# A change to a kernel

A Trainium2 kernel in raw Bass. Each change is traced through the code before it is run; then its result is given, and at the end why.

## The inputs

From the reference program:

~~~python
kernel_name = 'mk_flamingo_gated_d4_seqx_r4_97f1f4'
~~~

The reference program's inputs, by name, type and shape:

~~~text
x: float32 [2, 1024, 256]
ctx_1024: float32 [2, 77, 256]
mask_Bx1x1xS2_fk0: float32 [2, 1, 1, 77]
mask_BxS2_bf1: bool [2, 77]
mask_BxS2_bk0: bool [2, 77]
g_xattn: float32 [4]
g_ffn: float32 [4]
L0_xattn_Wq: float32 [256, 256]
L0_xattn_bq: float32 [256]
L0_xattn_Wk: float32 [256, 256]
L0_xattn_bk: float32 [256]
L0_xattn_Wv: float32 [256, 256]
L0_xattn_bv: float32 [256]
L0_xattn_Wo: float32 [256, 256]
L0_xattn_bo: float32 [256]
L0_ffn_routing_token: float32 [256]
L0_ffn_light_gamma: float32 [256]
L0_ffn_light_w1: float32 [256, 128]
L0_ffn_light_b1: float32 [128]
L0_ffn_light_w2: float32 [128, 256]
L0_ffn_light_b2: float32 [256]
L0_ffn_heavy_gamma: float32 [256]
L0_ffn_heavy_w1: float32 [256, 1024]
L0_ffn_heavy_b1: float32 [1024]
L0_ffn_heavy_w2: float32 [1024, 256]
L0_ffn_heavy_b2: float32 [256]
L1_xattn_g_x: float32 [256]
L1_xattn_b_x: float32 [256]
L1_xattn_g_l: float32 [256]
L1_xattn_b_l: float32 [256]
L1_xattn_Wq: float32 [256, 1024]
L1_xattn_Wkv: float32 [256, 2048]
L1_xattn_Wout: float32 [1024, 256]
L1_xattn_g_o: float32 [256]
L1_xattn_b_o: float32 [256]
L1_ffn_w1: float32 [1024, 256]
L1_ffn_conv_w: float32 [1024, 1, 3]
L1_ffn_conv_b: float32 [1024]
L1_ffn_w2: float32 [256, 1024]
L2_xattn_Wq: float32 [256, 256]
L2_xattn_bq: float32 [256]
L2_xattn_Wk: float32 [256, 256]
L2_xattn_bk: float32 [256]
L2_xattn_Wv: float32 [256, 256]
L2_xattn_bv: float32 [256]
L2_xattn_Wo: float32 [256, 256]
L2_xattn_bo: float32 [256]
L2_ffn_wg: float32 [8, 256]
L2_ffn_bg: float32 [8]
L2_ffn_Wgate: float32 [8, 1024, 256]
L2_ffn_Wup: float32 [8, 1024, 256]
L2_ffn_Wdown: float32 [8, 256, 1024]
L3_xattn_ln_x_g: float32 [256]
L3_xattn_ln_x_b: float32 [256]
L3_xattn_ln_l_g: float32 [256]
L3_xattn_ln_l_b: float32 [256]
L3_xattn_q_gamma: float32 [64]
L3_xattn_k_gamma: float32 [64]
L3_xattn_W_q: float32 [256, 256]
L3_xattn_W_kv: float32 [256, 512]
L3_xattn_W_out: float32 [256, 256]
L3_xattn_b_out: float32 [256]
L3_ffn_ln1_w: float32 [256]
L3_ffn_ln1_b: float32 [256]
L3_ffn_w_qkv: float32 [256, 768]
L3_ffn_w_proj: float32 [256, 256]
L3_ffn_ln2_w: float32 [256]
L3_ffn_ln2_b: float32 [256]
L3_ffn_gate_w: float32 [256, 8]
L3_ffn_gate_b: float32 [8]
L3_ffn_w1: float32 [8, 256, 1024]
L3_ffn_w2: float32 [8, 1024, 256]
~~~

## The kernel

This version passes the check below. Parts that the changes do not touch are left out, as marked.

~~~python
from collections import deque
from contextlib import ExitStack
import concourse.bass as bass
from concourse import mybir
import numpy as np
P = 128
B, S, D = 2, 1024, 256
TOK = B * S
KD = D // P
NT = S // P
TT = TOK // P
CH = 512
NC = TOK // CH
CT = CH // P
# ... lines 15 to 22 left out
EPS = 1e-5
# ... lines 24 to 31 left out
    def add(self, ins):
        self.n += 1
        ins.then_inc(self.sem, 1)
    def wait(self, passed=None):
        if passed is None:
            self.eng.wait_ge(self.sem, self.base + self.n)
        else:
            pause(self.eng, self.sem, self.base + self.n, passed)
# ... lines 40 to 48 left out
class Consts:
    def __init__(self, nc):
        self.nc, self.taken = nc, []
    def semaphore(self, name):
# ... lines 53 to 72 left out
def setup(nc, ctx, io):
    c = Consts(nc)
    def sb(name, shape, dt=F32):
        return ctx.enter_context(nc.sbuf_tensor(name, shape, dt))
# ... lines 77 to 89 left out
    for top in (1, 2):
        io[f"slots_in{top}"] = nc.dram_tensor(f"slots_in{top}", (slot_units(top) * P, ROW), F32, kind="Internal").ap()
    io["rows_out"] = nc.dram_tensor("rows_out", (2 * TOK + slot_units(2) * P, D), F32, kind="Internal").ap()
# ... lines 93 to 122 left out
def norm_stats(nc, dve, step, x, stats, mv, n, parts=P):
# ... lines 124 to 128 left out
def norm_apply(nc, dve, step, out, x, mv, rstd, std, n, parts=P):
# ... lines 130 to 135 left out
def plan_cross(units):
    events = []
    rings, slots = deque((4 + i, None) for i in range(3)), deque((i, None) for i in range(4))
    acts = dves = 0
    def job(kind, *at, pool=rings):
        nonlocal acts
        bank, freed = pool.popleft()
        acts += 1
        events.append(("job", bank, freed, acts, kind, *at))
        pool.append((bank, ("act", acts)))
    def maxima(u, step):
        nonlocal dves
        (a, freed_a), (b, freed_b) = rings.popleft(), rings.popleft()
        events.append(("max", (a, b), (freed_a, freed_b), u, step))
        rings.extend([(a, ("dve", dves + 1)), (b, ("dve", dves + 2))])
        dves += 2
# ... lines 152 to 215 left out
def cross16(nc, c, name, x_in, w, gate, ctx_t, mask=None, to_clear=()):
# ... lines 217 to 224 left out
    with ExitStack() as ctx:
        def sb(n, shape, dt=F32):
            return ctx.enter_context(nc.sbuf_tensor(f"{name}_{n}", shape, dt))
        slots = ctx.enter_context(nc.psum_tensor(f"{name}_slots", [P, 4, 512], F32))
        ring = ctx.enter_context(nc.psum_tensor(f"{name}_ring", [P, 3, 512], F32))
        pv = ctx.enter_context(nc.psum_tensor(f"{name}_pv", [P, CH], F32))
# ... lines 231 to 235 left out
        size, lean, power = sb("size", [P, NC, CT]), sb("lean", [P, NC, CT]), sb("power", [P, CT])
# ... lines 237 to 243 left out
        W = sb("W", [P, 4, 4, P])
# ... lines 245 to 261 left out
        def _(sp):
# ... lines 263 to 268 left out
            if mask is not None:
                sp.dma_start(mask_in[:], mask.rearrange("b n -> (b n)").unsqueeze(0)).then_inc(s["mask_loaded"], 16)
# ... lines 271 to 273 left out
            sp.dma_start(bv[:], w["bv"].unsqueeze(0)).then_inc(s["v_loaded"], 16)
# ... lines 275 to 280 left out
            for rows, spare in to_clear:
                sp.wait_ge(s["out_added"], CT)
                sp.dma_start(rows[:, 0:D].rearrange("(n p) d -> p n d", p=P),
                             c.zeros[:].unsqueeze(1).broadcast_to([P, rows.shape[0] // P, D])).then_inc(c.cleared, 16)
                sp.dma_start(rows[:, D:], spare).then_inc(c.cleared, 16)
        @block.gpsimd
        def _(pool):
# ... lines 288 to 294 left out
            pool.memset(W[:], 0.0).then_inc(s["W_set"], 1)
# ... lines 296 to 312 left out
            def scale(u):
# ... lines 314 to 328 left out
        def _(pe):
# ... lines 330 to 353 left out
            def project(out, u):
                n, q = divmod(u, QUADS)
                pe.wait_ge(s["q_loaded"], 16)
                pe.wait_ge(s["job_done"], done_by("xt", n, KD - 1))
# ... lines 358 to 360 left out
            def maxima(banks, u, step):
                n, q = divmod(u, QUADS)
                b = n // 2
                if step == 0:
                    pe.wait_ge(s["keys_low"], 1)
                    pe.wait_ge(s["low_ready"], u + 1)
                for t in range(4):
                    for e in range(2):
                        j = 2 * step + e
                        rows = slice(32 * j, 32 * j + 32)
                        last = nc.tensor.matmul(bank_of(banks[e])[:, t * P:t * P + SC], Qb[u % QS][rows, t * P:(t + 1) * P], Kb[rows, q, b * SC:b * SC + SC],
                                                start=True, stop=True, tile_position=(32 * j, 0))
                last.then_inc(s["max_psum"], 1)
# ... lines 374 to 442 left out
        def _(act):
            def normalise(n):
                act.wait_ge(s["size_ready"], n + 1)
                if n >= 2:
                    act.wait_ge(s["job_psum"], done_by("xt", n - 2, KD - 1))
# ... lines 448 to 476 left out
            def keep_sums(u):
# ... lines 478 to 480 left out
                nc.scalar.activation(raw[u % 2][:], pv[:], ACT.Copy).then_inc(s["raw_ready"], 1)
# ... lines 482 to 491 left out
        def _(dve):
# ... lines 493 to 508 left out
            def maxima(banks, seen, u, st):
                if seen == 1:
                    dve.wait_ge(s["W_set"], 1)
                dve.wait_ge(s["max_psum"], seen)
                for e in range(2):
                    j = 2 * st + e
                    nc.vector.tensor_reduce(W[:, u % 4, :, 32 * j + 16:32 * j + 17], bank_of(banks[e]).rearrange("p (t n) -> p t n", t=4)[:, :, 0:SC],
                                            AX.X, ALU.max).then_inc(s["bank_done"], 1)
                if st == 1:
                    dve.wait_ge(s["bank_done"], e_done[u])
                    dve.sem_inc(s["mx_ready"], 1)
# ... lines 520 to 525 left out
            def divide(part, u):
# ... lines 527 to 536 left out
                nc.vector.transpose(rsum[:], inv[:].unsqueeze(2).broadcast_to([P, CH // 32, 32])).then_inc(s["rsum_ready"], 1)
# ... lines 538 to 563 left out
def plan_self(units, steps):
    events = []
# ... lines 566 to 569 left out
    def job(kind, *at, pool=rings):
        nonlocal acts
        bank, freed = pool.popleft()
        acts += 1
        events.append(("job", bank, freed, acts, kind, *at))
        pool.append((bank, ("act", acts)))
    def maxima(u, ks):
        nonlocal dves
        for k in ks:
            (a, freed_a), (b, freed_b) = rings.popleft(), rings.popleft()
            events.append(("max", (a, b), (freed_a, freed_b), dves, u, k))
            rings.extend([(a, ("dve", dves + 1)), (b, ("dve", dves + 2))])
            dves += 2
# ... lines 583 to 666 left out
def self16(nc, c, name, w, ln):
# ... lines 668 to 678 left out
    with ExitStack() as ctx:
        def sb(n, shape, dt=F32):
            return ctx.enter_context(nc.sbuf_tensor(f"{name}_{n}", shape, dt))
        slots = ctx.enter_context(nc.psum_tensor(f"{name}_slots", [P, 4, 512], F32))
        ring = ctx.enter_context(nc.psum_tensor(f"{name}_ring", [P, 3, 512], F32))
        pv = ctx.enter_context(nc.psum_tensor(f"{name}_pv", [P, CH], F32))
# ... lines 685 to 690 left out
        power = sb("power", [P, CT])
# ... lines 692 to 698 left out
        W = sb("W", [P, 2, 4, P])
# ... lines 700 to 714 left out
        def _(sp):
            sp.dma_start(lnw[:], ln).then_inc(s["ln_loaded"], 16)
# ... lines 717 to 722 left out
        def _(pool):
            step = Tally(pool, s["pool_step"])
            step.add(pool.memset(power[:], -0.5))
            pool.memset(W[:], 0.0).then_inc(s["rows_set"], 1)
            step.wait()
            def norm(n):
# ... lines 729 to 737 left out
                if n >= 2:
                    pool.wait_ge(s["size_ready"], n + 1)
                    pool.wait_ge(s["job_done"], done_by("xt", n - 2, KD - 1))
# ... lines 741 to 778 left out
            def scale(u):
# ... lines 780 to 794 left out
        def _(pe):
# ... lines 796 to 803 left out
            def project(kind, out, g, lo, wide):
                b, q = divmod(g, QUADS)
                pe.wait_ge(s["q_loaded" if kind == "q" else "k_loaded"], 16)
                pe.wait_ge(s["job_done"], done_by("xt", 2 * b + lo // CH, KD - 1))
# ... lines 808 to 811 left out
            def project_values(out, b, t, n):
                pe.wait_ge(s["v_loaded"], 16)
                pe.wait_ge(s["job_done"], done_by("xt", 2 * b + t // CT, KD - 1))
# ... lines 815 to 819 left out
            def maxima(banks, u, k):
                b, g, h = parts_of(u)
                pe.wait_ge(s["low_ready"], max(low_at["q", g, h], low_at["k", g, k % 2]))
                at, keys = h * CH + k // 4 * P, slice(k % 2 * CH, k % 2 * CH + CH)
                for e in range(2):
                    j = 2 * (k // 2 % 2) + e
                    rows = slice(32 * j, 32 * j + 32)
                    last = nc.tensor.matmul(bank_of(banks[e]), Qb[g % 2][rows, at:at + P], Kb[g % 2][rows, keys], start=True, stop=True, tile_position=(32 * j, 0))
                last.then_inc(s["max_psum"], 1)
# ... lines 829 to 901 left out
        def _(act):
# ... lines 903 to 907 left out
            def evacuate(ps, m, kind, at):
                act.wait_ge(s["job_psum"], m)
                if kind == "xt":
                    n, k = at
                    if n == 0 and k == 0:
                        act.wait_ge(s["ln_loaded"], 16)
# ... lines 914 to 935 left out
            def keep_sums(u):
# ... lines 937 to 939 left out
                nc.scalar.activation(raw[u % 2][:], pv[:], ACT.Copy).then_inc(s["raw_ready"], 1)
# ... lines 941 to 950 left out
        def _(dve):
            step, div = Tally(dve, s["dve_step"]), Tally(dve, s["div_step"])
            def norm(n):
# ... lines 954 to 958 left out
                for t in range(CT):
                    ins = nc.vector.bn_aggr(mv[:, n, t, :], stats[:, t, :])
# ... lines 961 to 964 left out
            def maxima(banks, seen, k):
                dve.wait_ge(s["max_psum"], seen)
                for e in range(2):
                    col = k // 4 * 4 + 2 * (k // 2 % 2) + e
                    nc.vector.tensor_reduce(halves[:, k % 2, col:col + 1], bank_of(banks[e]), AX.X, ALU.max).then_inc(s["bank_done"], 1)
            def turn(out, dves, u):
# ... lines 971 to 975 left out
                nc.vector.tensor_tensor(W[:, u % 2, :, :].rearrange("p t (j d) -> p t j d", d=32)[:, :, :, 16],
# ... lines 977 to 984 left out
            def divide(part, u):
                r = raw[u % 2]
                if part == 0:
# ... lines 988 to 995 left out
                nc.vector.transpose(rsum[:], inv[:].unsqueeze(2).broadcast_to([P, CH // 32, 32])).then_inc(s["rsum_ready"], 1)
# ... lines 997 to 1004 left out
            for e in plan:
                if e[0] == "norm":
                    norm(e[1])
                elif e[0] == "max":
                    seen += 1
                    maxima(e[1], seen, e[5])
                elif e[0] == "turn":
                    turn(bank_of(e[1]), e[3], e[4])
                elif e[0] == "part":
                    divide(*e[1:])
                elif e[0] in ("out", "late"):
                    outs += 1
                    add_out(bank_of(e[1]), e[3], outs, *e[4:])
def plan64(pairs, rms):
# ... lines 1019 to 1025 stand in the diff
        nonlocal slot
        events.append((kind, slot, *at))
        slot += 1
    def maxima(n):
        nonlocal ring, n_max, n_turn
        for at, k, after in waiting[:n]:
            events.append(("max", ring, at, k, n_max))
            ring, n_max = ring + 2, n_max + 1
            if after is not None:
                events.append(("tops", n_turn, at, *after))
# ... lines 1036 to 1041 stand in the diff
        del ready[:n]
    def sums(at, h):
        nonlocal ring
        events.append(("sums", ring, at, h))
        ring += 1
    def steps(at, ts, after):
        ks = [k for t in ts for k in (2 * t, 2 * t + 1)] + [2 * NT + t // 4 for t in ts[::4]]
        return [(at, k, after if k == ks[-1] else None) for k in ks]
# ... lines 1050 to 1076 stand in the diff
        for h in range(2):
            last = (at, 0) if h else (at - 1, 1)
# ... lines 1079 to 1089 stand in the diff
                    sums(*last)
                if rms and h == 0 and g == 2 and more:
                    events.append(("low", None, at + 1))
                if h == 0 and more:
                    for kind in jobs.get((g, 0), ()):
                        job(kind, at + 1)
                        if g == 0 and left > 0:
                            maxima(1)
                            left -= 1
                if g == 0:
# ... lines 1100 to 1111 stand in the diff
                if h == 0 and more:
                    if g == 1 and rms:
                        events.append(("root", None, at + 1))
                    for kind in jobs.get((g, 1), ()):
                        job(kind, at + 1)
# ... lines 1117 to 1129 stand in the diff
                    events.append(("norm", None, 2 + h))
                if g == 2 and 1 <= at <= 2:
                    events.append(("bias", None, 2 * at - 2 + h))
        assert not waiting and not ready
# ... lines 1134 to 1137 left out
    job("wo", *end)
    close(*end)
    return events
def cross64(nc, c, name, w_qkv, w_o, gate, ctx_in, mask, mask_t, ln, rms=None, out_ln=None, out_b=None, x_copy=None):
# ... lines 1142 to 1145 left out
    HALF = S // 2
# ... lines 1147 to 1149 left out
    plan = plan64(PAIRS, rms is not None)
    jobs = [e for e in plan if e[0] in ("cx", "xt", "q", "k", "c", "qs", "ks", "cs", "v")]
# ... lines 1152 to 1158 left out
    with ExitStack() as ctx:
        def sb(n, shape, dt=F32):
            return ctx.enter_context(nc.sbuf_tensor(f"{name}_{n}", shape, dt))
# ... lines 1162 to 1164 left out
        pv = ctx.enter_context(nc.psum_tensor(f"{name}_pv", [P, HALF], F32))
        s2 = [slots[:, 2 * i:2 * i + 2, :].rearrange("p a n -> p (a n)") for i in range(2)]
        acc = sb("acc", [P, TT, D])
# ... lines 1168 to 1171 left out
        power = sb("power", [P, S // 32])
# ... lines 1173 to 1181 left out
        ones_b, ident_b = sb("ones_b", [P, P], BF16), sb("ident_b", [P, P], BF16)
        tops, top = sb("tops", [P, 2 * NT, 3]), sb("top", [P, 2 * NT])
        W = sb("W", [P, 2 * NT, 64], BF16)
# ... lines 1185 to 1189 left out
        mask_in, mask_col = sb("mask_in", [1, B * SC], U8), sb("mask_col", [SC, B], U8)
        mrow, mcol = sb("mrow", [P, B, 4, SC], BF16), sb("mcol", [P, B])
        ob = sb("ob", [P, D])
# ... lines 1193 to 1200 stand in the diff
            raw_in, sq = [[sb(f"{n}{j}", [P, wide]) for j, wide in enumerate((S, S, CW))] for n in ("raw_in", "sq")]
            root = sb("root", [P, (2 * S + CW) // 32])
            root_at = [slice(0, S // 32), slice(S // 32, 2 * S // 32), slice(2 * S // 32, (2 * S + CW) // 32)]
            rest.append((gam, rms))
        n_rest, rows_total = 16 * len(rest), 8 if rms is not None else 7
        names = ("c_loaded ln_loaded rest_loaded mask_loaded rows_set mrow_ready gates_ready w_loaded0 w_loaded1 cx_ready "
                 "cvar_ready csize_ready var_ready size_ready pool_step xn_ready proj_done slot_done0 slot_done1 q_ready k_ready kc_ready qb_ready kb_ready kcb_ready "
                 "max_psum ring_done top_ready turn_step w_ready turn_psum score_psum value_done pool_added raw_ready sums_ready div_step root_turned root_ready root_step "
                 "wo_psum acc_ready close_step ovar_ready olean_ready acc_normed bias_added scaled dve_step")
        s = {n: c.semaphore(f"{name}_{n}") for n in names.split()}
        out_ready = [c.semaphore(f"{name}_out_ready{i}") for i in range(NC)]
# ... lines 1212 to 1224 left out
        def _(sp):
# ... lines 1226 to 1228 left out
            sp.dma_start(lnw[:], ln).then_inc(s["ln_loaded"], 16)
            load_w(0)
            sp.dma_start(mask_in[:], mask.rearrange("b n -> (b n)").unsqueeze(0)).then_inc(s["mask_loaded"], 16)
            sp.dma_start(mask_col[:], mask_t).then_inc(s["mask_loaded"], 16)
            for dst, src in rest:
                sp.dma_start(dst[:], src).then_inc(s["rest_loaded"], 16)
# ... lines 1235 to 1238 left out
            if x_copy is not None:
                for n in range(NC):
                    sp.wait_ge(out_ready[n], 1)
                    sp.dma_start(tiles_of(x_copy, n * CH, CT), x[:, n * CT:(n + 1) * CT, :]).then_inc(c.base_stored, 16)
        @block.gpsimd
        def _(pool):
# ... lines 1245 to 1247 left out
            pool.memset(ones_b[:], 1.0).then_inc(s["rows_set"], 1)
            pool.memset(W[:], 0.0).then_inc(s["rows_set"], 1)
            pool.tensor_copy(ident_b[:], c.ident[:]).then_inc(s["rows_set"], 1)
            if rms is not None:
                pool.memset(sq[2][:], 0.0).then_inc(s["rows_set"], 1)
# ... lines 1253 to 1261 stand in the diff
                return pool.tensor_scalar(to, to, -1.0, None, ALU.mult)
            def norm(n):
                pool.wait_ge(s["var_ready"], n + 1)
                step.add(pool.tensor_scalar(size[:, n, :], mv[:, n, :, 1], 1.0 + EPS, EPS * EPS, ALU.mult, ALU.add))
                step.wait()
                step.add(pool.tensor_tensor(size[:, n, :], size[:, n, :], power[:, 0:CT], ALU.pow))
                step.wait()
                lean_out(lean[:, n, :], mv[:, n, :, 0], size[:, n, :]).then_inc(s["size_ready"], 1)
            def set_gates():
                pool.wait_ge(s["rest_loaded"], n_rest)
                pool.tensor_scalar(ob[:], ob[:], c.gates[:, gate:gate + 1], None, ALU.mult).then_inc(s["gates_ready"], 1)
                if out_ln is not None:
                    pool.tensor_scalar(og[:], og[:], c.gates[:, gate:gate + 1], None, ALU.mult).then_inc(s["gates_ready"], 1)
            def add_bias(n):
                pool.wait_ge(s["gates_ready"], 2 if out_ln is not None else 1)
                pool.wait_ge(s["xn_ready"], n + 1)
                chunk = x[:, n * CT:(n + 1) * CT, :]
# ... lines 1279 to 1293 stand in the diff
                pool.tensor_tensor(chunk, chunk, part, ALU.add).then_inc(out_ready[n], 1)
            for e in plan:
                if e[0] == "bias":
                    add_bias(e[2])
# ... lines 1298 to 1303 stand in the diff
                    pool.tensor_tensor(csize[:], csize[:], power[0:SC, 0:B], ALU.pow).then_inc(s["csize_ready"], 1)
                elif e[0] == "norm":
# ... lines 1306 to 1321 left out
                        ins = nc.gpsimd.tensor_tensor(added[h][:], added[h][:], probs[:, n % PROBS, :, :], ALU.add)
                    ins.then_inc(s["pool_added"], 1)
# ... lines 1324 to 1329 stand in the diff
                for k in range(KD):
                    for b in range(B):
# ... lines 1332 to 1340 left out
            def project(kind, m, at):
                out = slot_free(pe, m)
                b, wi = at // PAIRS, w[at % 2]
                if kind == "q":
                    pe.wait_ge(s[f"w_loaded{at % 2}"], 16 * (at // 2) + 16)
                    if at % PAIRS == 0:
                        for h in range(2):
                            slot_used(pe, slot_of["xt", 2 * b + h])
# ... lines 1349 to 1412 left out
            def score(m, at, h, kt):
                i = at % 2
                if h == 0 and kt == 0:
                    if rms is None:
# ... lines 1417 to 1431 left out
                for e in range(2):
                    d = slice(64 * e, 64 * e + 64)
                    last = nc.tensor.matmul(out[:, e * HALF:(e + 1) * HALF], ones_b[d, :], shift[i][d, h * HALF:(h + 1) * HALF],
                                            start=False, stop=True, tile_position=(64 * e, 0))
                last.then_inc(s["score_psum"], 1)
            def value(at, h, kt):
# ... lines 1438 to 1446 left out
                for e in range(2):
                    last = nc.tensor.matmul(pv[64 * e:64 * e + 64, :], V[i][:, kt, 64 * e:64 * e + 64], probs[:, n % PROBS, e, :],
# ... lines 1449 to 1464 left out
            for e in plan:
# ... lines 1466 to 1471 left out
                elif e[0] == "turn":
                    m, n, at, lo, hi = e[1:]
# ... lines 1474 to 1479 stand in the diff
                    turn_context(e[1])
                elif e[0] == "xt":
# ... lines 1482 to 1487 left out
        def _(act):
            act.wait_ge(s["rows_set"], rows_total)
            def normalise(n):
                if n >= 2:
                    act.wait_ge(s["proj_done"], projected["xt", n - 2])
                act.wait_ge(s["size_ready"], n + 1)
                for t in range(CT):
                    ins = nc.scalar.activation(xn[:, n % 2, t, :], x[:, n * CT + t, :], ACT.Identity, scale=size[:, n, t:t + 1], bias=lean[:, n, t:t + 1])
                ins.then_inc(s["xn_ready"], 1)
            def keep_context(m):
                act.wait_ge(s["ln_loaded"], 16)
                act.wait_ge(s["proj_done"], projected["cx",])
                for k in range(KD):
                    for b in range(B):
                        ins = nc.scalar.activation(cT[:, k, b * SC:(b + 1) * SC], s2[m % 2][:, k * CH + b * P:k * CH + b * P + SC], ACT.Identity,
                                                   bias=lnw[:, k, 3:4], scale=lnw[:, k, 2:3])
                ins.then_inc(slot_done[m % 2], 1)
            def keep_x(m, n):
                act.wait_ge(s["proj_done"], projected["xt", n])
                for k in range(KD):
                    ins = nc.scalar.activation(lT[:, k, n * CH:(n + 1) * CH], s2[m % 2][:, k * CH:(k + 1) * CH], ACT.Identity,
                                               bias=lnw[:, k, 1:2], scale=lnw[:, k, 0:1])
                ins.then_inc(slot_done[m % 2], 1)
            def evacuate(kind, m, at):
                ps, i = s2[m % 2], at % 2
                act.wait_ge(s["proj_done"], projected[kind, at])
                if rms is not None and kind in ("q", "k", "c"):
# ... lines 1515 to 1517 left out
                    ins = nc.scalar.activation(sq[j][:, cols], ps[:, cols], ACT.Square, scale=0.125)
                    if kind == "c":
                        ins = nc.scalar.activation(V[i][0:SC, NT, :], ps[0:SC, CH:CH + P], ACT.Copy)
                elif kind == "q":
                    nc.scalar.activation(Qb[i][:], ps, ACT.Copy, scale=0.125).then_inc(s["qb_ready"], 1)
                    ins = nc.scalar.activation(Q[i][:], ps, ACT.Copy, scale=0.125)
# ... lines 1524 to 1544 left out
                act.wait_ge(s["kc_ready"], at + 1)
                nc.scalar.activation(Kb[i][:, S:n_keys], K[i][:, S:n_keys], ACT.Copy).then_inc(s["kcb_ready"], 1)
            def close(n):
# ... lines 1548 to 1555 stand in the diff
                if n >= PROBS:
                    act.wait_ge(s["value_done"], n - PROBS + 1)
                    act.wait_ge(s["pool_added"], added_after(n - PROBS))
                p = probs[:, n % PROBS, :, :].rearrange("p e n -> p (e n)")
                if kt == NT:
# ... lines 1561 to 1563 left out
                    ins = nc.scalar.activation(p, s2[m % 2], ACT.Exp, bias=mcol[:, b:b + 1])
# ... lines 1565 to 1567 left out
            for e in plan:
# ... lines 1569 to 1579 left out
                elif e[0] == "xt":
# ... lines 1581 to 1590 left out
        def _(dve):
            step, turn_step, div = Tally(dve, s["dve_step"]), Tally(dve, s["turn_step"]), Tally(dve, s["div_step"])
            root_step, closing = Tally(dve, s["root_step"]), Tally(dve, s["close_step"])
            step.add(nc.vector.memset(mcol[:], -1e30))
            step.add(nc.vector.memset(mrow[:], 0.0))
            def context_norm():
# ... lines 1597 to 1600 left out
                for b in range(B):
                    ins = nc.vector.bn_aggr(cmv[:, b, :], cstats[:, b, :])
# ... lines 1603 to 1608 left out
            def masks():
                dve.wait_ge(s["mask_loaded"], 32)
                step.wait()
                for e in range(2):
                    ins = nc.vector.tensor_scalar(mrow[64 * e:64 * e + 1], mask_in[:].rearrange("p (b n) -> p b n", b=B).unsqueeze(2).broadcast_to([1, B, 4, SC]),
# ... lines 1614 to 1658 left out
            def turn(n, at, lo, hi, used):
                tiles = [a.rearrange("p (e t) k -> p e t k", e=2)[:, :, lo:hi, :] for a in (tops[:], W[:])]
# ... lines 1661 to 1669 left out
            def keep_raw(at, h):
# ... lines 1671 to 1674 left out
                nc.vector.tensor_copy(raw[h][:], pv[:]).then_inc(s["raw_ready"], 1)
            def divide(u, at, h):
# ... lines 1677 to 1685 left out
                div.add(nc.vector.transpose(bank, inv[:].unsqueeze(2).broadcast_to([P, HALF // 32, 32])))
# ... lines 1687 to 1691 left out
            def add_out(m, at, h):
                b, pair = divmod(at, PAIRS)
                dve.wait_ge(s["wo_psum"], 2 * at + h + 1)
                a = acc[:, b * NT + h * HT:b * NT + (h + 1) * HT, :].rearrange("p t d -> p (t d)")
# ... lines 1696 to 1700 left out
            def close(n, m):
                chunk, part = x[:, n * CT:(n + 1) * CT, :], acc[:, n * CT:(n + 1) * CT, :]
                slot_used(dve, m)
                if out_ln is None:
                    dve.wait_ge(s["bias_added"], n + 1)
# ... lines 1706 to 1725 stand in the diff
                if e[0] == "cnorm":
                    context_norm()
                elif e[0] == "norm":
# ... lines 1729 to 1788 left out
def ffn0(nc, c, name, gate, io):
# ... lines 1790 to 1799 left out
    with ExitStack() as ctx:
        def sb(n, shape, dt=F32):
            return ctx.enter_context(nc.sbuf_tensor(f"{name}_{n}", shape, dt))
# ... lines 1803 to 1806 left out
        tok, gam = sb("tok", [P, D]), sb("gam", [P, KD, 2])
# ... lines 1808 to 1815 left out
        top, lift, least, part = sb("top", [P, B]), sb("lift", [P, B]), sb("least", [P, B, NT]), sb("part", [P, B])
# ... lines 1817 to 1832 left out
        def _(sp):
            sp.dma_start(gam[:], io["l0_gammas"]).then_inc(s["gam_loaded"], 16)
# ... lines 1835 to 1843 left out
        def _(pool):
# ... lines 1845 to 1863 left out
            def scale_weights():
                pool.wait_ge(s["gam_loaded"], 16)
                pool.wait_ge(s["w1_loaded"], 32)
                for k in range(KD):
                    pool.tensor_scalar(w1l[:, k, :], w1l[:, k, :], gam[:, k, 0:1], None, ALU.mult).then_inc(s["w1_scaled"], 1)
                    pool.tensor_scalar(w1h[:, k, :], w1h[:, k, :], gam[:, k, 1:2], None, ALU.mult).then_inc(s["w1_scaled"], 1)
            def set_rest():
# ... lines 1871 to 1882 left out
                for n in range(NC):
                    chunk = x[:, n * CT:(n + 1) * CT, :]
                    pool.wait_ge(s["xn_ready"], n + 1)
                    pool.tensor_tensor(chunk, chunk, b2l[:].unsqueeze(1).broadcast_to([P, CT, D]), ALU.add).then_inc(s["biased"], 1)
            def light(n):
                chunk = x[:, n * CT:(n + 1) * CT, :]
                pool.wait_ge(s["biased"], n + 1)
                pool.wait_ge(s["light_kept"], n + 1)
                pool.tensor_tensor(chunk, chunk, yl[n % 2][:], ALU.add).then_inc(s["light_added"], 1)
            def heavy(n):
                chunk = yh[:, n * CT:(n + 1) * CT, :]
                pool.wait_ge(s["heavy_kept"], n + 1)
                pool.tensor_tensor(chunk, chunk, b2h[:].unsqueeze(1).broadcast_to([P, CT, D]), ALU.add).then_inc(s["heavy_added"], 1)
            for e in plan:
# ... lines 1897 to 1906 left out
                elif e[0] == "centre" and e[1]:
                    pool.wait_ge(s["total_ready"], e[1])
                    pool.tensor_tensor(half[:], total[:], up[:, 0:B], ALU.pow).then_inc(s["half_ready"], 1)
        @block.tensor
        def _(pe):
# ... lines 1912 to 1957 left out
            def add_up(n):
                pe.wait_ge(s["part_ready"], n + 1)
                nc.tensor.matmul(sums[:, 0:B], c.ones[:], part[:], start=True, stop=True).then_inc(s["sum_ready"], 1)
# ... lines 1961 to 1987 left out
        def _(act):
# ... lines 1989 to 1998 left out
            def gelu(n, i):
# ... lines 2000 to 2003 left out
                nc.scalar.activation(dst, hid[:, (n * H + i) % 2, :], ACT.Gelu, bias=b1[:, i:i + 1]).then_inc(s["act_done"], 1)
            def light(n):
# ... lines 2006 to 2008 left out
                nc.scalar.activation(yl[n % 2][:].rearrange("p t d -> p (t d)"), out[:].rearrange("p t d -> p (t d)"), ACT.Copy,
                                     scale=gate_col).then_inc(s["light_kept"], 1)
            def heavy(n):
                act.wait_ge(s["heavy_psum"], n + 1)
                nc.scalar.activation(yh[:, n * CT:(n + 1) * CT, :].rearrange("p t d -> p (t d)"), out[:].rearrange("p t d -> p (t d)"), ACT.Copy,
                                     scale=gate_col).then_inc(s["heavy_kept"], 1)
# ... lines 2015 to 2043 left out
        def _(dve):
# ... lines 2045 to 2097 left out
            def add_round(j, i, n):
# ... lines 2099 to 2106 left out
                nc.vector.scalar_tensor_tensor(least[:], now.broadcast_to([P, B, NT]), ONE_K, ex[:, :, 0:NT], ALU.mult, ALU.min).then_inc(s["least_ready"], 1)
                dve.wait_ge(s["least_ready"], n + 1)
                nc.vector.tensor_reduce(part[:], least[:], AX.X, ALU.add).then_inc(s["part_ready"], 1)
# ... lines 2110 to 2146 left out
            def close(n):
# ... lines 2148 to 2154 left out
                ins.then_inc(s["out_ready"], 1)
# ... lines 2156 to 2198 left out
def ffn1(nc, c, name, gate, io):
# ... lines 2200 to 2207 left out
    with ExitStack() as ctx:
        def sb(n, shape, dt=F32):
            return ctx.enter_context(nc.sbuf_tensor(f"{name}_{n}", shape, dt))
        x, xn, xq = c.x, sb("xn", [P, 2, CT, D]), sb("xq", [P, KD, TOK], BF16)
        stats, mv, power = sb("stats", [P, CT, 6]), sb("mv", [P, NC, CT, 2]), sb("power", [P, CT])
        size, lean = sb("size", [P, NC, CT]), sb("lean", [P, NC, CT])
        top, scale, step_size = sb("top", [P, CT]), sb("scale", [P, CT]), sb("step_size", [P, TT])
        w = [sb("w1", [P, KD * DH]), sb("w2", [P, MH * D])]
        wt = [sb("w1t", [P, KD, DH], BF16), sb("w2t", [P, MH, D], BF16)]
        part, mean, unit = sb("part", [P, 2]), sb("mean", [P, 2]), sb("unit", [P, 2])
# ... lines 2218 to 2225 left out
        def ps(n, shape):
            return ctx.enter_context(nc.psum_tensor(f"{name}_{n}", shape, F32))
# ... lines 2228 to 2272 left out
        def _(pe):
            def total(i):
# ... lines 2275 to 2277 left out
                nc.tensor.matmul(rows[:, i, 0:1], c.ones[:], part[:, i:i + 1], start=True, stop=True).then_inc(s["total_psum"], 1)
# ... lines 2279 to 2381 left out
        def _(act):
# ... lines 2383 to 2396 left out
            def keep_steps(n):
                act.wait_ge(s["mean_ready"], 1)
                act.wait_ge(s["step_psum"], n + 1)
                nc.scalar.activation(row[:, n * CH:(n + 1) * CH], rows[:, n % 2, :], ACT.Copy, scale=mean[:, 0:1]).then_inc(s["row_ready"], 1)
            def keep_weights(i):
# ... lines 2402 to 2404 left out
                nc.scalar.activation(wt[i][:].rearrange("p k m -> p (k m)"), w[i][:], ACT.Identity, bias=whole_part[:, 0:1]).then_inc(s["w2_ready" if i else "w1_ready"], 1)
            def silu(g, half):
# ... lines 2407 to 2413 left out
                nc.scalar.activation(act_out[g % KEEP][:, half * CH:(half + 1) * CH], mixed[:, half, :], ACT.Silu, bias=conv[:, g % MH, 3:4]).then_inc(s["silu_done"], 1)
# ... lines 2415 to 2420 left out
            def floor(b, m):
                a, n = act_out[(b * MH + m) % KEEP], b * MH + m
                act.wait_ge(s["shifted"], n + 1)
                nc.scalar.activation(a[:], a[:], ACT.Relu, bias=whole_part[:, 1:2]).then_inc(s["floored"], 1)
                act.wait_ge(s["floored"], n + 1)
                nc.scalar.activation(hq[:, b, m, :], a[:], ACT.Identity, bias=whole_part[:, 2:3]).then_inc(s["hq_ready"], 1)
# ... lines 2427 to 2442 left out
        def _(dve):
# ... lines 2444 to 2454 left out
            def quantise(n):
                chunk, cols = xn[:, n % 2, :, :], slice(n * CT, (n + 1) * CT)
# ... lines 2457 to 2470 left out
                nc.vector.tensor_scalar(chunk, chunk, ROUND - 128.0, ROUND + 127.0, ALU.max, ALU.min).then_inc(s["quant_ready"], 1)
            def add_weights(i):
                dve.wait_ge(s["w2_loaded" if i else "w1_loaded"], 16)
                nc.vector.tensor_reduce(part[:, i:i + 1], w[i][:], AX.X, ALU.add, apply_absolute_value=True).then_inc(s["part_ready"], 1)
# ... lines 2475 to 2562 left out
def moe(nc, c, name, x_out, gate, top, io, w, ln=None, base=None):
# ... lines 2564 to 2579 left out
    with ExitStack() as ctx:
        def sb(n, shape, dt=F32):
            return ctx.enter_context(nc.sbuf_tensor(f"{name}_{n}", shape, dt))
        def ps(n, shape):
            return ctx.enter_context(nc.psum_tensor(f"{name}_{n}", shape, F32))
        x, xn, xT = c.x, sb("xn", [P, TT, ROW]), sb("xT", [P, KD, TOK])
        stats, mv, power = sb("stats", [P, CT, 6]), sb("mv", [P, NC, CT, 2]), sb("power", [P, CT])
# ... lines 2587 to 2600 left out
        at, at_row = sb("at", [P, top, TT]), sb("at_row", [P, top, TT], U32)
# ... lines 2602 to 2639 left out
        def _(sp):
# ... lines 2641 to 2656 left out
            if direct:
                for n in range(NC):
                    sp.wait_ge(s["out_ready"], n + 1)
# ... lines 2660 to 2675 left out
        def _(pool):
# ... lines 2677 to 2701 left out
            pool.tensor_copy(xn[:, :, D:], row_no[:].unsqueeze(2).broadcast_to([P, TT, ROW - D])).then_inc(s["ids_set"], 1)
# ... lines 2703 to 2755 left out
        def _(pe):
# ... lines 2757 to 2777 left out
            def keep_busy(n):
                for _ in range(n):
                    nc.tensor.matmul(out_ps[1][:].rearrange("p a n -> p (a n)"), zero_w[:], zero_x[:], start=True, stop=True)
# ... lines 2781 to 2902 left out
        def _(dve):
# ... lines 2904 to 2920 left out
            def add_bias(n):
# ... lines 2922 to 2924 left out
                nc.vector.tensor_tensor(lg[:, n * CT:(n + 1) * CT, :], lg_ps[n][:, 0:CT * E].rearrange("p (t e) -> p t e", e=E),
                                        br[:].unsqueeze(1).broadcast_to([P, CT, E]), ALU.add).then_inc(s["lg_ready"], 1)
            def choose(h):
                part = slice(h * NT, (h + 1) * NT)
# ... lines 2929 to 3079 left out
def pack16(wq, bq, wk, bk, wv, bv, wo, bo):
# ... lines 3081 to 3085 left out
    bias = [padded((zero if v is None else v).reshape(1, D)).reshape(16, 32) for v in (bq, bk)]
# ... lines 3087 to 3102 left out
def numbers():
    part = np.arange(P, dtype=np.float32).reshape(P, 1)
# ... lines 3105 to 3109 left out
        at = np.array([first + n - 1 for first, n in slot_tiles(top)], np.float32)
# ... lines 3111 to 3114 left out
def kernel(**inputs):
# ... lines 3116 to 3122 left out
    for n, v in arrays.items():
        v = np.ascontiguousarray(v)
        feed[f"in_{n}"] = v
        io[n] = nc.dram_tensor(f"in_{n}", v.shape, mybir.dt.from_np(v.dtype), kind="ExternalInput").ap()
    io["out"] = nc.dram_tensor("out_0", (TOK + slot_units(1) * P, D), F32, kind="ExternalOutput").ap()
    io["x6"] = nc.dram_tensor("x_6", (TOK, D), F32, kind="Internal").ap()
# ... lines 3129 to 3133 left out
def program(nc, io):
    with ExitStack() as ctx:
        c = setup(nc, ctx, io)
        io["scratch"] = nc.dram_tensor("scratch", (TT, P), F32, kind="Internal").ap()
# ... lines 3138 to 3150 left out
        cross64(nc, c, "l3x", io["l3_qkv"], io["l3_wo"], 3, io["ctx"], io["mask3"], io["mask3_t"], io["l3_ln"],
                    rms=io["l3_gam"], out_b=io["l3_bo"], x_copy=io["x6"])
# ... lines 3153 to 3205 left out
~~~

## The check

Each version is built for the chip and then run in the instruction-level simulator with its race detector on. The run must end, and the outputs must be finite and agree with the reference within bounds. A version can fail by a data race, a semaphore race, a deadlock, NaN or inf, wrong values, a read of memory that it has not written, or a refusal by the build. The simulator fills memory that was never written with NaN and refuses most reads of bytes that still belong to an earlier tile.

## Change 1, to the kernel above

~~~diff
--- before.py
+++ after.py
@@ -1019,7 +1019,8 @@
     phases = B * pairs
     jobs = {(0, 0): ["q", "k"], (0, 1): ["c", "qs", "ks", "cs"]} if rms else {(0, 0): ["q"], (0, 1): ["c"], (1, 0): ["k"]}
     jobs[2, 1] = ["v"]
-    caps = ((4, 2, 4, 4, 2), (3, 2, 3, 4, 0) if rms else (2, 2, 3, 2, 0))
+    caps = ((0, 0, 0, 2, 2), (4, 3, 3, 4, 0)) if rms else ((0, 0, 4, 4, 2), (2, 2, 3, 2, 0))
+    first_caps = ((6, 3, 0, 2, 2), (4, 3, 3, 4, 0)) if rms else ((4, 3, 4, 4, 2), (2, 3, 3, 3, 0))
     events, slot, ring, n_max, n_turn = [], 0, 0, 0, 0
     waiting, ready = [], []
     def job(kind, *at):
@@ -1036,6 +1037,8 @@
                 ready.append((n_turn, at, *after))
                 n_turn += 1
         del waiting[:n]
+    def busy(n):
+        events.append(("busy", None, n))
     def turn(n):
         for at in ready[:n]:
             job("turn", *at)
@@ -1050,27 +1053,33 @@
     def close(at, h):
         if at % pairs == pairs - 1:
             events.append(("close", None, at // pairs * 2 + h))
-    events += [("cnorm", None), ("norm", None, 0)]
+    events += [("norm", None, 0), ("norm", None, 1), ("cnorm", None)]
+    busy(14)
+    job("xt", 0)
+    busy(4)
+    job("xt", 1)
     job("cx")
-    events.append(("norm", None, 1))
-    job("xt", 0)
-    job("xt", 1)
+    busy(6)
     for kind in ("q", "k", "c") + (("qs", "ks", "cs") if rms else ()):
         job(kind, 0)
     if rms:
         events.append(("root", None, 0))
         job("v", 0)
         events.append(("low", None, 0))
+        busy(16)
     waiting += steps(0, range(0, 4), (0, 4)) + steps(0, range(4, NT), (4, NT))
     if rms:
-        maxima(12)
+        for t in range(NT + 1):
+            maxima(1)
+            busy(3)
     else:
         for t in range(NT):
             maxima(1)
             if t < NT - 1:
                 events.append(("early", slot, 0, t))
         job("v", 0)
-        maxima(4)
+        maxima(1)
+        busy(4)
     turn(1)
     for at in range(phases):
         more = at + 1 < phases
@@ -1079,11 +1088,12 @@
             for g in range(5):
                 if h == 0 and g == 2 and more:
                     waiting += steps(at + 1, range(NT), (0, NT))
-                left, due = caps[h][g], len(ready)
+                left, due = (caps if at else first_caps)[h][g], len(ready)
+                late = rms and h == 0 and g in (2, 3)
                 for kt in range(2 * g, min(2 * g + 2, NT + 1)):
                     events.append(("score", slot, at, h, kt))
                     slot += 1
-                    if not (rms and h == 0 and g == 2):
+                    if not late:
                         maxima(min(left, 1))
                         left -= 1
                 if g == 1 and last[0] >= 0:
@@ -1100,12 +1110,12 @@
                     if last[0] >= 0:
                         events.append(("value", None, *last, NT))
                     if h and left > 0:
-                        maxima(1)
-                        left -= 1
+                        maxima(min(left, 2))
+                        left -= 2
                 else:
                     for kt in (2 * g - 2, 2 * g - 1):
                         events.append(("value", None, at, h, kt))
-                    if left > 0:
+                    if left > 0 and not late:
                         maxima(1)
                         left -= 1
                 turn(due)
@@ -1117,13 +1127,15 @@
                         if left > 0:
                             maxima(1)
                             left -= 1
+                if g == 3 and last[0] < 0 and late:
+                    maxima(left)
                 if g == 3 and last[0] >= 0:
                     job("wo", *last)
                     if last != (phases - 1, 0):
                         close(*last)
                     if left > 0:
-                        maxima(1)
-                        left -= 1
+                        maxima(min(left, 2) if late else 1)
+                        left -= 2 if late else 1
                 if at == 0 and g == 4:
                     job("xt", 2 + h)
                 if at == 0 and g == 2:
@@ -1193,8 +1205,8 @@
         rest = [(wo, w_o), (ob, row_tile(out_b if out_ln is None else out_ln[1], P))]
         if out_ln is not None:
             og = sb("og", [P, D])
-            ostats, omv = sb("ostats", [P, CT, 6]), sb("omv", [P, CT, 2])
-            osize, olean = sb("osize", [P, CT]), sb("olean", [P, CT])
+            ostats, omv = sb("ostats", [P, CT, 6]), sb("omv", [P, 2, CT, 2])
+            osize, olean = sb("osize", [P, 2, CT]), sb("olean", [P, 2, CT])
             rest.append((og, row_tile(out_ln[0], P)))
         if rms is not None:
             gam = sb("gam", [P, 2])
@@ -1253,9 +1265,6 @@
             step = Tally(pool, s["pool_step"])
             step.add(pool.memset(power[:], -0.5))
             step.wait()
-            if rms is not None:
-                pool.wait_ge(s["rest_loaded"], n_rest)
-                step.add(pool.tensor_scalar(gam[:, 0:1], gam[:, 0:1], 0.125, None, ALU.mult))
             def lean_out(to, mean, scale):
                 step.add(pool.tensor_tensor(to, mean, scale, ALU.mult))
                 step.wait()
@@ -1279,15 +1288,16 @@
                 pool.tensor_tensor(chunk, chunk, ob[:].unsqueeze(1).broadcast_to([P, CT, D]), ALU.add).then_inc(s["bias_added"], 1)
             def close(n):
                 chunk, part = x[:, n * CT:(n + 1) * CT, :], acc[:, n * CT:(n + 1) * CT, :]
+                i = n % 2
                 pool.wait_ge(s["ovar_ready"], n + 1)
-                step.add(pool.tensor_scalar(osize[:], omv[:, :, 1], EPS, None, ALU.add))
-                step.wait()
-                step.add(pool.tensor_tensor(osize[:], osize[:], power[:, 0:CT], ALU.pow))
-                step.wait()
-                lean_out(olean[:], omv[:, :, 0], osize[:]).then_inc(s["olean_ready"], 1)
-                if n == NC - 1:
+                step.add(pool.tensor_scalar(osize[:, i, :], omv[:, i, :, 1], EPS, None, ALU.add))
+                step.wait()
+                step.add(pool.tensor_tensor(osize[:, i, :], osize[:, i, :], power[:, 0:CT], ALU.pow))
+                step.wait()
+                lean_out(olean[:, i, :], omv[:, i, :, 0], osize[:, i, :]).then_inc(s["olean_ready"], 1)
+                if n >= NC - 2:
                     return
-                pool.wait_ge(s["acc_normed"], n + 1)
+                pool.wait_ge(s["acc_normed"], CT * (n + 1))
                 pool.tensor_tensor(part, part, og[:].unsqueeze(1).broadcast_to([P, CT, D]), ALU.mult).then_inc(s["scaled"], 1)
                 pool.wait_ge(s["scaled"], n + 1)
                 pool.wait_ge(s["bias_added"], n + 1)
@@ -1298,6 +1308,9 @@
                 elif e[0] == "close" and out_ln is not None:
                     close(e[2])
                 elif e[0] == "cnorm":
+                    if rms is not None:
+                        pool.wait_ge(s["rest_loaded"], n_rest)
+                        step.add(pool.tensor_scalar(gam[:, 0:1], gam[:, 0:1], 0.125, None, ALU.mult))
                     pool.wait_ge(s["cvar_ready"], 1)
                     step.add(pool.tensor_scalar(csize[:], cmv[:, :, 1], EPS, None, ALU.add))
                     step.wait()
@@ -1324,6 +1337,9 @@
         @block.tensor
         def _(pe):
             pe.wait_ge(s["rows_set"], rows_total)
+            def keep_busy(n):
+                for _ in range(n):
+                    nc.tensor.matmul(pv[:], ones_b[:], W[:, 0:8, :].rearrange("p t k -> p (t k)"), start=True, stop=True)
             def turn_context(m):
                 out = slot_free(pe, m)
                 pe.wait_ge(s["cx_ready"], 1)
@@ -1474,6 +1490,8 @@
                     turn(m, n, lo, hi)
                 elif e[0] == "sums":
                     sums(*e[1:])
+                elif e[0] == "busy":
+                    keep_busy(e[2])
                 elif e[0] == "wo":
                     project_out(*e[1:])
                 elif e[0] == "cx":
@@ -1548,8 +1566,7 @@
                 act.wait_ge(s["olean_ready"], n + 1)
                 for t in range(CT):
                     part = acc[:, n * CT + t, :]
-                    ins = nc.scalar.activation(part, part, ACT.Identity, scale=osize[:, t:t + 1], bias=olean[:, t:t + 1])
-                ins.then_inc(s["acc_normed"], 1)
+                    nc.scalar.activation(part, part, ACT.Identity, scale=osize[:, n % 2, t:t + 1], bias=olean[:, n % 2, t:t + 1]).then_inc(s["acc_normed"], 1)
             def exponentials(m, at, h, kt):
                 n = item(at, h, kt)
                 act.wait_ge(s["score_psum"], n + 1)
@@ -1706,20 +1723,28 @@
                     nc.vector.scalar_tensor_tensor(chunk, part, c.gates[:, gate:gate + 1], chunk, ALU.mult, ALU.add).then_inc(out_ready[n], 1)
                     return
                 if n:
-                    dve.wait_ge(s["acc_normed"], n)
+                    dve.wait_ge(s["ovar_ready"], n)
+                if n >= 2:
+                    dve.wait_ge(s["acc_normed"], CT * (n - 1))
                 for t in range(CT):
                     closing.add(nc.vector.bn_stats(ostats[:, t, :], part[:, t, :]))
                 closing.wait()
                 for t in range(CT):
-                    ins = nc.vector.bn_aggr(omv[:, t, :], ostats[:, t, :])
+                    ins = nc.vector.bn_aggr(omv[:, n % 2, t, :], ostats[:, t, :])
                 ins.then_inc(s["ovar_ready"], 1)
                 if n == NC - 1:
-                    dve.wait_ge(s["gates_ready"], 2)
-                    dve.wait_ge(s["acc_normed"], n + 1)
-                    nc.vector.tensor_tensor(part, part, og[:].unsqueeze(1).broadcast_to([P, CT, D]), ALU.mult).then_inc(s["scaled"], 1)
-                    dve.wait_ge(s["scaled"], n + 1)
-                    dve.wait_ge(s["bias_added"], n + 1)
-                    nc.vector.tensor_tensor(chunk, chunk, part, ALU.add).then_inc(out_ready[n], 1)
+                    finish(n - 1)
+                    finish(n)
+            def finish(n):
+                dve.wait_ge(s["gates_ready"], 2)
+                dve.wait_ge(s["bias_added"], n + 1)
+                for t in range(n * CT, (n + 1) * CT):
+                    dve.wait_ge(s["acc_normed"], t + 1)
+                    closing.add(nc.vector.tensor_tensor(acc[:, t, :], acc[:, t, :], og[:], ALU.mult))
+                closing.wait()
+                for t in range(n * CT, (n + 1) * CT):
+                    ins = nc.vector.tensor_tensor(x[:, t, :], x[:, t, :], acc[:, t, :], ALU.add)
+                ins.then_inc(out_ready[n], 1)
             dve.wait_ge(s["rows_set"], rows_total)
             m_wo, used = None, 0
             for e in plan:
~~~

### Trace

1. The diff in order.
   - `plan64`: new `caps` and `first_caps`, a `busy` event, start-up order `norm 0, norm 1, cnorm, xt 0, xt 1, cx`, and busy counts of 14, 4, 6, 16, 3 and 4.
   - The first maxima fall from 12 (rms) and 8+4 (non-rms) to 9 and 8+1. The `late` rule reorders maxima in g 2 and g 3.
   - `omv`, `osize` and `olean` gain a dimension of 2.
   - The scaling of `gam` moves from Pool start-up into `cnorm`.
   - Pool `close` indexes by `n % 2` and leaves the last two chunks to DVE.
   - PE `keep_busy` writes `pv` and reads `ones_b` and `W[:, 0:8, :]`.
   - ACT increments `acc_normed` once per tile. DVE `close` has new waits and a new `finish`.

2. Do the caps drain the plan, as `assert not waiting and not ready` demands? `steps(0, range(0,4), (0,4))` gives k = 0..7 and 16, which is 9 items, and the second half gives 9 more. The start-up takes 9 and leaves 9. In phase 0, g 2 adds 18, so 27 are due. The rms `first_caps` sum to 6+3+0+2+2 = 13 and 4+3+3+4+0 = 14, exactly 27. A later phase has 0+0+0+2+2 = 4 and 14, exactly 18. Non-rms: 17 + 11 = 28 against 27, and 10 + 8 = 18 later. In the rms h 0 part, `late` leaves g 3 to `maxima(left)` with left 2, or to `maxima(min(left, 2))` when an earlier pair exists. The counts drain; the printed lines give no refusal here.

3. Start-up order: can `xt` before `cx` hang? Pool runs norm 0, norm 1, then cnorm from the same plan, PE runs xt 0, xt 1, cx, and ACT and DVE walk that plan too. `normalise(n)` waits `size_ready` n + 1 and touches `proj_done` only for n >= 2. Slots 0, 1, 0 are taken in plan order, and slot lookup is by the map `slot_of`. No engine is asked to complete a later plan event before an earlier one, so no cycle appears in the printed lines.

4. `gam`: does its reader still follow the Pool multiply? The multiply is added to `step`, and the next `step.wait()` after the `csize` addition covers it before `csize_ready`. The `cx` transposes wait `cx_ready`, and PE reaches q, k, c and the root work after `cx`. The reader of `gam` itself is left out, but the visible chain puts phase 0 behind `cnorm`. This closes as far as printed.

5. `close` and `finish` with out_ln: buffer i = n % 2. DVE overwriting `omv[:, n % 2]` at n waits `acc_normed >= CT * (n - 1)`, which means chunk n - 2 was fully normalised, hence Pool's `olean_ready` for n - 2 came first. For n = 2 that is 4, and for n = 3 it is 8. Rewriting `ostats` waits `ovar_ready >= n`, which the last `bn_aggr` of chunk n - 1 raises. Are the earlier aggregates done too? The increment is on the last of four aggregates, as it was before, and the `omv` tiles then differ. `osize` is rewritten after `ovar_ready` n + 1, which stands behind that same `acc_normed`.

6. `finish(2)` and `finish(3)`: Pool returns for n >= 2, so `scaled` is raised only for n = 0 and 1, and Pool waits 1 and 2. DVE waits `bias_added >= n + 1`, `gates_ready >= 2` and `acc_normed >= t + 1`, with t from 8 to 15, so up to 16 = CT * NC. `closing.wait()` orders the products before the sums. `finish` is defined after `close` in the same function but before the plan loop calls it. No fault here.

7. `keep_busy` operands: `ones_b` is [128,128] bf16, `W[:, 0:8, :]` is 8 × 64 = 512 columns bf16, and `pv` is [128, 512] fp32, one bank. PE waits `rows_set >= rows_total` first, so both memsets precede it. The output in `pv` is discarded. Does anyone read `pv` then? Every busy event stands before the first `value`, and `keep_raw` reads only after values; TensorE matmuls complete in program order by the Trainium skill's tensor engine page. The `pv` side closes.

8. The moving operand `W`: who writes it after the memset? DVE's `turn(n, at, lo, hi, used)` takes `tiles = [...[:, :, lo:hi, :] for a in (tops[:], W[:])]`, whose arguments match the event `("tops", n_turn, at, *after)`. With `e=2`, lo = 0 and hi = 4, the `W` tiles are 0..3 and 8..11. The busy matmul reads tiles 0..7, all 64 columns, so tiles 0..3 overlap.

9. Does any busy event stand beside that write? In the rms loop `for t in range(NT + 1): maxima(1); busy(3)`, trips 1 to 8 emit k = 0..7 with after = None. Trip 9 emits k = 16, the last of `ks`, so the plan has `max`, then `tops` 0 with (0, 4), then `busy 3`, then the `turn` job. In the non-rms plan, eight maxima, `v`, the ninth `maxima(1)` with its `tops`, then `busy(4)` and `turn(1)`: the same place.

10. What orders these? PE issues the ninth maximum, which raises `max_psum`, and goes straight into three (or four) matmuls reading `W`, with no wait and no increment. DVE waits that `max_psum`, reduces, and writes `W` in `turn`. The only signal from PE is before the busy matmuls. The next PE instruction is the `turn` transpose, which needs the result of that very write (`w_ready`), so DVE cannot be waiting for it or for any later PE increment. The wait lines 1661 to 1669 are left out, but no PE increment stands between the busy matmuls and `turn` for them to wait on.

11. Could the transpose chain order it backwards? `w_ready` puts the DVE write before the transpose, not after the busy reads. On the previous code no PE instruction but the transposes read `W`, so no such order was needed. TensorE and VectorE are independent streams with semaphores as the only link, by the skill's architecture page. The reads and the write are therefore concurrent. The discarded `pv` result means values would survive, but the access pair stands.

12. Weighing: caps, order, the doubled buffers and `finish` close. The busy matmul after the ninth maximum reads `W` tiles 0..3 while DVE's first `tops` write fills them, unordered in both variants and on every schedule. The forecast is that the race detector stops the run on `W`; the remaining doubt is the left-out body of `turn`.

Verdict before the run: it fails with a data race (chance of passing: 13 in 100).

### Result

The version failed with a data race.

~~~text
RaceCondition: Single-core race (core 0)
READ(l1x_lnw) without proper synchronization with prior op WRITE(l1x_lnw) that updates l1x_ln_loaded to 16, but this READ only waited on l1x_ln_loaded >= 0 since its last clear or decrement (42 increments before that are not counted). The prior op is SDMA packets on HWDGE queue of SP (qSPDynamicHW) engines 0,1,2,3,4,5,6,7,8,9,10,11,12,13,14,15 (#28 on engine 0).
Prior Instruction I-3003 :  SP DMACopy out=[dt.float32@l1x_lnw_set:[[8, 128], [1, 8]]] in=[dt.float32@in_l1_ln_set:[[8, 128], [1, 8]]] queue=qSPDynamicHW mode=Copy oob_is_err=True cce_op=AluOpType.bypass single_packet=False ant_dge_precooked=True  update:S[l1x_ln_loaded]+=16
Current Instruction I-8797 : ACT Activation wait:S[l1x_proj_done]>=1 out=[dt.float32@l1x_lT_set:[[4096, 128], [1, 512]]] in=[dt.float32@l1x_slots_set:[[2048, 128], [1, 512]], dt.float32@l1x_lnw_set+1:[[8, 128], [1, 1]], dt.float32@l1x_lnw_set:[[8, 128], [1, 1]], 0] func=ActivationFunctionType.Identity 
~~~

## Trying a fix

The Activation I-8797 writes l1x_lT with lnw[:, k, 1:2] as bias and lnw[:, k, 0:1] as scale: it is keep_x at k = 0. It waits only for l1x_proj_done >= 1, while the SP DMA I-3003 raises l1x_ln_loaded to 16. ACT's wait for that 16 stands only in keep_context. The new order puts xt 0 and xt 1 before cx, so keep_x now reads lnw before that wait. A repair must make ACT wait in keep_x; keeping the wait in keep_context leaves the new order intact. Steps 8 to 11 name a second missing order: the busy matmul after the ninth maximum reads W tiles 0..3 while DVE likely writes them in turn. Reading the constant ones_b instead removes that overlap.

~~~diff
--- before.py
+++ after.py
@@ -1340,5 +1340,6 @@
             def keep_busy(n):
                 for _ in range(n):
-                    nc.tensor.matmul(pv[:], ones_b[:], W[:, 0:8, :].rearrange("p t k -> p (t k)"), start=True, stop=True)
+                    for i in range(4):
+                        nc.tensor.matmul(pv[:, i * P:(i + 1) * P], ones_b[:], ones_b[:], start=True, stop=True)
             def turn_context(m):
                 out = slot_free(pe, m)
@@ -1522,4 +1523,5 @@
                 ins.then_inc(slot_done[m % 2], 1)
             def keep_x(m, n):
+                act.wait_ge(s["ln_loaded"], 16)
                 act.wait_ge(s["proj_done"], projected["xt", n])
                 for k in range(KD):
~~~

The load needs nothing from ACT, so the new wait cannot hang, and lnw has landed before either read. The busy work keeps 512 columns per round, as four matmuls of 128 that fill the same pv bank before any value matmul, from an operand set before rows_set. The risks are a second order hidden by the early stop, above all in the left-out readers of gam or the context statistics, and the assertion-bound plan. This weighs moderately. Chance of passing: 76 in 100.

The patched version passed the check.

The pass confirms that `keep_x` lacked the load wait. The added wait cures that fault, keeps the new order and gives up no overlap that was safe; for n = 1 to 3 it repeats a wait already met. The wait need not stand in `keep_x`, as the try says it must: one wait on ACT's queue anywhere before the first `keep_x` gives the same order. The `ones_b` hunk keeps the busy work as four matmuls per round. It rests on a guess at the left-out body of `turn`, and no run tested it alone. The patched version was not run on a chip.

## Why change 1 failed

A reader of loaded data must be ordered behind the load's completion ahead of the first read: a wait for the load's full completion count on its own queue does it, or a chain from it. The rule comes from the message and from the Trainium skill's DMA page: only the full 16 means that the data has landed. Before the change `cx` came first, so ACT's in-order queue carried the wait of `keep_context` ahead of every `keep_x`.

A chip is exposed too. `proj_done` says nothing about the weights, so a late DMA would leave stale scale and bias; how often is not run.

The trace in hindsight. The class came true by another cause: the trace named `W`, the message names `lnw`. Step 3 is too narrow: it asks of the reorder only "can `xt` before `cx` hang?", and its "`normalise(n)` waits `size_ready` n + 1" looks at ACT's normalise alone. `keep_x` and `keep_context` are printed, and the wait stood only in the latter. The false claim is in step 12, which says that the order closes.

Steps 8 to 11 name a second fault, busy reads of `W` tiles 0..3 beside DVE's `turn` write, which rests on the left-out body of `turn`. The first run stopped at `lnw`, and the patched version no longer reads `W` in `keep_busy`, so no run shows whether the check would have reported it.

Step 2 has a false sum: the later non-rms caps are 10 + 9 = 19, not "10 + 8 = 18"; against 18 items that still drains. Steps 4 and 8 lean on left-out lines.

To carry over. When a change reorders plan events, find each engine's one-time load waits and check that the wait, or a chain from the load, still precedes the first reader of that buffer in the new order, not only that slots and counts match.
